# A change to a kernel

A Trainium2 kernel in raw Bass. Each change is traced through the code before it is run; then its result is given, and at the end why.

## The inputs

The reference program's inputs, by name, type and shape:

~~~text
L0_attn_a_x: float32 [2, 1024, 256]
L0_attn_a_Wq: float32 [256, 256]
L0_attn_a_Wk: float32 [256, 64]
L0_attn_a_Wv: float32 [256, 64]
L0_attn_a_Wo: float32 [256, 256]
L0_attn_a_b_out: float32 [256]
L0_attn_b_W_in: float32 [768, 256]
L0_attn_b_b_in: float32 [768]
L0_attn_b_W_out: float32 [256, 256]
L0_attn_b_b_out: float32 [256]
L0_ffn_Wr: float32 [256, 4]
L0_ffn_br: float32 [4]
L0_ffn_Wg: float32 [4, 256, 1024]
L0_ffn_Wu: float32 [4, 256, 1024]
L0_ffn_Wd: float32 [4, 1024, 256]
L1_attn_a_Wq: float32 [256, 256]
L1_attn_a_bq: float32 [256]
L1_attn_a_Wk: float32 [256, 256]
L1_attn_a_bk: float32 [256]
L1_attn_a_Wv: float32 [256, 256]
L1_attn_a_bv: float32 [256]
L1_attn_a_Wo: float32 [256, 256]
L1_attn_a_bo: float32 [256]
L1_attn_b_Wq: float32 [256, 256]
L1_attn_b_bq: float32 [256]
L1_attn_b_Wk: float32 [64, 256]
L1_attn_b_bk: float32 [64]
L1_attn_b_Wv: float32 [64, 256]
L1_attn_b_bv: float32 [64]
L1_attn_b_Wo: float32 [256, 256]
L1_attn_b_bo: float32 [256]
L1_ffn_gate_w: float32 [256, 8]
L1_ffn_w_gate: float32 [8, 256, 176]
L1_ffn_w_up: float32 [8, 256, 176]
L1_ffn_w_down: float32 [8, 176, 256]
L1_ffn_sw_gate: float32 [256, 352]
L1_ffn_sw_up: float32 [256, 352]
L1_ffn_sw_down: float32 [352, 256]
~~~

## The kernel

This version passes the check below. Parts that the changes do not touch are left out, as marked.

~~~python
from contextlib import ExitStack
import concourse.bass as bass
from concourse import mybir
ALU = mybir.AluOpType
ACT = mybir.ActivationFunctionType
AX_X = mybir.AxisListType.X
F32 = mybir.dt.float32
BF16 = mybir.dt.bfloat16
U32 = mybir.dt.uint32
P = 128
D = 256
FT = D // P
NB, SEQ = 2, 1024
NTOK = NB * SEQ
NT = NTOK // P
BT = SEQ // P
NG = NT // 4
# ... lines 18 to 20 left out
GQ = 4
QK_COLS = D + D // GQ
NEG = -1e30
COLS = [(half, j) for half in range(2) for j in range(4 * half + 4)]
STEPS = [(i, j, c) for c, (half, j) in enumerate(COLS) for i in range(max(j, 4 * half), 4 * half + 4)]
LAST_STEP = [max(s for s, step in enumerate(STEPS) if step[2] == c) for c in range(len(COLS))]
GROUPS = [(0,), (1,), (2, 3), (4,), (5,), (6,), (7,), (8,), (9,), (10, 11)]
MAX_STEPS = [(0, i, h) for i in range(4) for h in (0, 2)] + [(1, i, h) for i in range(4, 8) for h in range(GQ)]
SLOTS = 3
# ... lines 30 to 35 stand in the diff
RING_MAX = [k + (k > 2) + (k > 4) + (k > 11) + (k > 13) for k in range(len(MAX_STEPS))]
TURN_MAX1_AT, TURN_OUT1_AT, TURN_OUT0_AT, TURN_MAX0_AT = 3, 7, 17, 20
MAX_AT = [0, 0, 1, 4, 5, 8, 10, 11, 12, 13, 14, 15, 18, 19, 21, 22, 23, 25, 26, 27, 29, 30, 31, 33]
FIRST_TURN_MAX1_AT = 6
FIRST_OWN_AT = [s for s in range(6) for _ in range(2)]
FIRST_MAX_AT = [7, 7, 8, 8, 9, 9, 10, 11, 12, 13, 14, 15, 18, 19, 21, 22, 23, 25, 26, 27, 29, 30, 31, 33]
class Core:
    def __init__(self, nc, ctx):
        self.nc, self.ctx, self.shared, self.counted = nc, ctx, {}, {}
        self.x = self.sb("x_res", [P, NT, D], F32)
        self.yn = self.sb("y_norm", [P, NT, D], F32)
        self.yt = self.sb("y_t", [P, FT, NTOK], F32)
        self.cx_pad = self.sb("ctx", [P, NT * D + D], F32)
        self.cx = self.cx_pad[:, 0:NT * D]
        self.stats = self.sb("ln_stats", [P, NT, 6], F32)
        self.mv = self.sb("ln_mv", [P, NT, 2], F32)
        self.rstd = self.sb("ln_rstd", [P, NT], F32)
        self.vareps = self.sb("ln_vareps", [P, NT], F32)
        self.mhalf = self.sb("minus_half", [P, NT], F32)
# ... lines 55 to 60 stand in the diff
        self.sorted = nc.dram_tensor("sorted_rows", [L1_TILES * P, D], F32, kind="Internal").ap()
        self.results = nc.dram_tensor("result_rows", [L1_TILES * P, D], F32, kind="Internal").ap()
        self.zeros_out = self.sem("zeros_out")
    def sb(self, name, shape, dt):
        return self.ctx.enter_context(self.nc.sbuf_tensor(name, shape, dt))
    def sem(self, name):
        return self.ctx.enter_context(self.nc.semaphore(name))
# ... lines 68 to 71 left out
class Carve:
    def __init__(self, region, at=0):
        self.region, self.at = region, at
    def take(self, free, dt=F32, parts=P):
        n = 1
        for f in free:
            n *= f
        words = n if dt == F32 else (n + 1) // 2
        v = self.region[0:parts, self.at:self.at + words]
        self.at += words
        assert self.at <= self.region.shape[1], self.at
        if dt != F32:
            v = v.bitcast(dt)
        if len(free) == 2:
            v = v.rearrange("p (a b) -> p a b", a=free[0])
        if len(free) == 3:
            v = v.rearrange("p (a b c) -> p a b c", a=free[0], b=free[1])
        return v
# ... lines 90 to 94 left out
        self.sem, self.base = sem, base
    def at(self, n):
        return n + self.base if self.base else n
class Stage:
    def count(self, c, kind, **totals):
        counted = []
        for name, total in totals.items():
            key = f"{kind}_{name}"
# ... lines 103 to 110 left out
    def scalar(self, act): pass
    def tensor(self, pe): pass
    def vector(self, dve): pass
class Start(Stage):
    def __init__(self, c, x, identf, identb):
        self.c, self.x_dram, self.identf, self.identb = c, x, identf, identb
# ... lines 117 to 122 stand in the diff
        x = self.x_dram.rearrange("b (t p) d -> p (b t) d", p=P)
        for g in range(NG):
            sp.dma_start(c.x[:, 4 * g:4 * g + 4, :], x[:, 4 * g:4 * g + 4, :]).then_inc(self.x_in[g], 16)
        sp.dma_start(c.identf[:, :], self.identf).then_inc(self.const_in, 16)
        sp.dma_start(c.identb[:, :], self.identb).then_inc(self.const_in, 16)
# ... lines 128 to 132 left out
    def gpsimd(self, pool):
        c = self.c
        pool.memset(c.mhalf[:, :], -0.5).then_inc(self.consts, 1)
        pool.memset(c.half[:, :], 0.5).then_inc(self.consts, 1)
        pool.memset(self.zeros, 0.0).then_inc(self.consts, 1)
# ... lines 138 to 145 stand in the diff
        self.stat = c.shared_sem("ln_stat")
        self.aggr = c.shared_sem("ln_aggr")
        self.veps = c.shared_sem("ln_veps")
        self.rstd = c.shared_sem("ln_rstd")
        self.norm = c.shared_sem("ln_norm")
        self.turned = c.shared_sem("ln_turned")
        self.yt0 = c.shared_sem("ln_yt0")
        self.yt1 = c.shared_sem("ln_yt1")
    def ready(self, eng, g):
        eng.wait_ge(self.yt0, NG * self.k + g + 1)
        eng.wait_ge(self.yt1, NG * self.k + g + 1)
    def normed(self, eng, t):
        eng.wait_ge(self.norm, NT * self.k + t + 1)
    def vector(self, dve):
# ... lines 160 to 166 left out
        def normalize(g):
            dve.wait_ge(self.rstd, NG * k + g + 1)
            for t in range(4 * g, 4 * g + 4):
                dve.tensor_scalar(c.yn[:, t, :], c.x[:, t, :], c.mv[:, t, 0:1], c.rstd[:, t:t + 1],
                                  ALU.subtract, ALU.mult).then_inc(self.norm, 1)
        def copies(g):
            dve.wait_ge(self.turned, FT * (NG * k + g + 1))
            dve.tensor_copy(c.yt[:, 1, 512 * g:512 * g + 512], c.bank[5 + 2 * (g % 2)][:, :]).then_inc(self.yt1, 1)
# ... lines 175 to 195 left out
    def tensor(self, pe):
        c, k = self.c, self.k
        for g in range(NG):
            self.normed(pe, 4 * g + 3)
            for f in range(FT):
# ... lines 201 to 205 left out
                mm.then_inc(self.turned, 1)
    def scalar(self, act):
        c, k = self.c, self.k
        for g in range(NG):
            act.wait_ge(self.turned, FT * (NG * k + g) + 1)
            act.activation(c.yt[:, 0, 512 * g:512 * g + 512], c.bank[4 + 2 * (g % 2)][:, :],
                           ACT.Copy).then_inc(self.yt0, 1)
class Project(Stage):
    def __init__(self, c, k, source, w, before):
        self.c, self.k, self.source, self.w, self.before = c, k, source, w, before
        self.turned = c.shared_sem("project_turned")
        self.ot0 = c.shared_sem("project_ot0")
        self.ot1 = c.shared_sem("project_ot1")
        self.prod = c.shared_sem("project_prod")
        self.added = c.shared_sem("project_added")
    def tensor(self, pe):
        c, k = self.c, self.k
        def turn(g):
            self.before(pe, g)
            for f in range(FT):
                if g >= 2:
                    pe.wait_ge([self.ot0, self.ot1][f], NG * k + g - 1)
                for q in range(4):
                    mm = pe.transpose(c.bank[4 + 2 * (g % 2) + f][:, P * q:P * q + P],
                                      self.source(4 * g + q, f), c.identf[:, :])
                mm.then_inc(self.turned, 1)
        def multiply(g):
            pe.wait_ge(self.ot0, NG * k + g + 1)
            pe.wait_ge(self.ot1, NG * k + g + 1)
            for q in range(4):
                t = 4 * g + q
                if t >= 4:
                    pe.wait_ge(self.added, NT * k + t - 3)
                for f in range(FT):
                    mm = pe.matmul(c.bank[q][:, 0:D], c.yt[:, f, P * t:P * t + P], self.w(t, f),
                                   start=(f == 0), stop=(f == FT - 1))
                mm.then_inc(self.prod, 1)
# ... lines 243 to 247 left out
    def scalar(self, act):
        c, k = self.c, self.k
        for g in range(NG):
            act.wait_ge(self.turned, FT * (NG * k + g) + 1)
            act.activation(c.yt[:, 0, 512 * g:512 * g + 512], c.bank[4 + 2 * (g % 2)][:, :],
                           ACT.Copy).then_inc(self.ot0, 1)
    def copy(self, dve, g):
        c, k = self.c, self.k
        dve.wait_ge(self.turned, FT * (NG * k + g + 1))
        dve.tensor_copy(c.yt[:, 1, 512 * g:512 * g + 512], c.bank[5 + 2 * (g % 2)][:, :]).then_inc(self.ot1, 1)
    def vector(self, dve):
        self.copy(dve, 0)
    def finish_vector(self, dve, g):
# ... lines 261 to 263 left out
        for t in range(4 * g, 4 * g + 4):
            dve.wait_ge(self.prod, NT * k + t + 1)
# ... lines 266 to 269 left out
    def done(self, eng, g):
        eng.wait_ge(self.added, NT * self.k + 4 * g + 4)
class Attention(Stage):
    def __init__(self, c, name, ln, hd, w, wo, tables, bias, bias_out, mask_q, identb, side_loads, late_loads):
        self.c, self.ln, self.hd = c, ln, hd
        self.nkv = D // GQ // hd
        self.units = NB * self.nkv
        self.scale = float(hd) ** -0.5
# ... lines 278 to 286 left out
        self.q_dram = nc.dram_tensor(name + "_q", [3, NB * D, SEQ], BF16, kind="Internal").ap()
        self.k_dram = nc.dram_tensor(name + "_k", [3, NB * D // GQ, SEQ], BF16, kind="Internal").ap()
# ... lines 289 to 296 left out
        self.vp = [r.take([BT, 32]) for _ in range(SLOTS)]
        self.mparts = [r.take([4, P], BF16) for _ in range(2)]
        self.mneg = [r.take([4, GQ]) for _ in range(2)]
        self.mrest = [r.take([4, GQ]) for _ in range(2)]
        self.mrows = [r.take([512], BF16) for _ in range(2)]
        self.rden = [r.take([4, GQ]) for _ in range(2)]
        yn, yt = Carve(c.yn.rearrange("p t d -> p (t d)")), Carve(c.yt[:, 0, :])
        self.qp_words = [at.take([GQ * SEQ // 2]) for at in (yn, yn, yt)]
        self.qp = [words.bitcast(BF16).rearrange("p (h t) -> p h t", h=GQ) for words in self.qp_words]
        both = r.at
        self.w = r.take([FT, 3 * P])
        self.cos = r.take([BT, hd])
        self.sin = r.take([BT, hd])
        self.bias = r.take([3 * P])
        cx = Carve(c.cx)
# ... lines 312 to 319 stand in the diff
        self.p = [r.take([GQ, 4, P]) for _ in range(P_RING)]
# ... lines 321 to 344 stand in the diff
        with eng.Fori(0, rounds) as k:
            for i in range(1, SLOTS + 1):
                unit(k * SLOTS + i, i % SLOTS, left=ahead)
        for u in range(1 + rounds * SLOTS, self.units):
            unit(u, u % SLOTS, left=self.units - 1 - u)
    def each_unit(self, unit):
        for u in range(self.units):
            unit(u, u % SLOTS, left=self.units - 1 - u)
    def ring_max(self, u, k):
# ... lines 354 to 357 left out
        return u * RING_UNIT + (RING_MAX[k] - 4)
# ... lines 359 to 376 left out
    def in_ring(self, eng, item):
        eng.wait_ge(self.ring.sem, self.ring.at(item + 1))
    def out_of_ring(self, eng, item):
        eng.wait_ge(self.ring_done.sem, self.ring_done.at(item + 1))
    def sync(self, sp):
        d, hd = self.dram, self.hd
        for dst, src in ((self.w, d["w"].rearrange("(f p) n -> p f n", p=P)),
# ... lines 384 to 386 left out
            sp.dma_start(dst, src).then_inc(self.w_in.sem, 16)
        for dst, src in ((self.wo, d["wo"].rearrange("(f p) n -> p f n", p=P)),
                         (self.bias_out, d["bias_out"].partition_broadcast(P)),
                         (self.mq, d["mq"])):
            sp.dma_start(dst, src).then_inc(self.wo_in.sem, 16)
        if self.max_at:
            sp.dma_start(self.mq_low[64:P], d["mq"][0:64, :]).then_inc(self.wo_in.sem, 16)
            sp.dma_start(self.ident_low[64:P], d["identb"][0:64, :]).then_inc(self.wo_in.sem, 16)
        def load(u, slot):
            for at in self.copies:
                row = at
                for a in range(3):
# ... lines 399 to 403 left out
                    sp.dma_start(self.kp[slot][row:row + hd * n, :], self.k_dram[0:n, bass.ds(u * hd, hd), :])\
                        .then_inc(self.k_in.sem, 16)
                    row += hd * n
# ... lines 407 to 410 left out
        for n in range(3 * NG):
            g, f = divmod(n, 3)
            b, at = divmod(512 * g, SEQ)
            rows = P if f < FT else QK_COLS - D
            if f < FT:
                dst = self.q_dram[:, b * D + P * f:b * D + P * f + P, at:at + 512]
            else:
                dst = self.k_dram[:, b * rows:b * rows + rows, at:at + 512]
# ... lines 419 to 435 stand in the diff
            if left > 1:
                self.in_ring(sp, self.ring_max(u + 1, 0))
                load(u + 2, (slot + 2) % SLOTS)
            if left:
                load_max(u + 1, 0, (slot + 1) % SLOTS)
            if isinstance(u, int) and self.side_loads:
                self.side_loads.pop(0)(sp)
        self.every_unit(sp, unit, ahead=2)
# ... lines 444 to 447 left out
    def gpsimd(self, pool):
        c, hd = self.c, self.hd
        self.ln.ready(pool, NG - 1)
        pads = [(parts, 0.0) for parts in self.mparts]
# ... lines 452 to 458 left out
        for n, (rows, value) in enumerate(pads):
            if n == 2 + self.slot_pads * 2:
                pool.wait_ge(self.prod.sem, self.prod.at(NT))
            if n:
                pool.wait_ge(self.pads.sem, self.pads.at(n))
            pool.memset(rows, value).then_inc(self.pads.sem, 1)
        pool.wait_ge(self.pads.sem, self.pads.at(len(pads)))
# ... lines 466 to 470 left out
        def copy_v(u, slot):
            pool.tensor_copy(self.vp[slot][:, :, 0:hd],
                             v_flat[:, bass.ds(u * (BT * hd), BT * hd)].rearrange("p (b d) -> p b d", d=hd))\
                .then_inc(self.vp_in.sem, 1)
        def split_max(u, half):
            neg, rest = self.mneg[half], self.mrest[half]
            part = [self.mparts[half][:, :, GQ * i:GQ * i + GQ] for i in range(3)]
            done = u * 8 + 4 * half
# ... lines 479 to 482 left out
            pool.tensor_copy(part[0], neg).then_inc(self.m_neg.sem, 1)
            pool.wait_ge(self.m_neg.sem, self.m_neg.at(done + 1))
            pool.tensor_tensor(rest, neg, part[0], ALU.subtract).then_inc(self.m_neg.sem, 1)
            pool.wait_ge(self.m_neg.sem, self.m_neg.at(done + 2))
            pool.nop(nofuse=True)
            pool.tensor_copy(part[1], rest).then_inc(self.m_neg.sem, 1)
            pool.wait_ge(self.m_neg.sem, self.m_neg.at(done + 3))
            pool.tensor_tensor(part[2], rest, part[1], ALU.subtract).then_inc(self.m_neg.sem, 1)
            pool.wait_ge(self.m_neg.sem, self.m_neg.at(done + 4))
        def unit(u, slot, left):
            first = isinstance(u, int) and u == 0
# ... lines 494 to 510 left out
        pool.wait_ge(self.v_done.sem, self.v_done.at(NT))
        pool.wait_ge(self.pads.sem, self.pads.at(2 + self.slot_pads * SLOTS))
# ... lines 513 to 515 left out
    def vector(self, dve):
        c, hd = self.c, self.hd
# ... lines 518 to 520 left out
        if hd != 8:
            dve.tensor_tensor(self.cos, self.cos, self.sin, ALU.add).then_inc(self.rotm.sem, 1)
        def rotate(t):
            bt = t % BT
            z = by_head(c.bank[t % 4][:, 0:QK_COLS])
            zv = by_head(c.bank[t % 4][:, QK_COLS:3 * P])
            a, b, out = self.rot[t % 2], self.rotb[t % 2], by_head(self.qk[t % 4])
            aa, bb = by_head(a), by_head(b)
            cos = over(self.cos[:, bt, :], 1, heads)
            v = self.v[:, (t // BT) * self.nkv:(t // BT + 1) * self.nkv, bt, :]
            dve.wait_ge(self.prod.sem, self.prod.at(t + 1))
            if t >= 4:
                dve.wait_ge(self.turned.sem, self.turned.at(3 * (t // 4)))
            if t >= 2:
                dve.wait_ge(self.qk_done.sem, self.qk_done.at(t - 1))
            if hd == 8:
                h = hd // 2
                dve.tensor_tensor(aa, z, cos, ALU.mult).then_inc(self.rotm.sem, 1)
                dve.tensor_tensor(bb[:, :, 0:h], z[:, :, h:hd], over(self.sin[:, bt, 0:h], 1, heads),
# ... lines 540 to 546 stand in the diff
                dve.tensor_tensor(aa, z, by_head(self.bias[:, 0:QK_COLS]), ALU.add).then_inc(self.rotm.sem, 1)
# ... lines 548 to 576 stand in the diff
                n = (i + 1) * P
                bank = self.ring_bank(u, k)
                both = c.psum[:, bank:bank + 2, :]
                if half == 0:
                    src, dst = both[:, :, 0:n], self.mneg[0][:, i, h:h + 2]
                else:
                    src, dst = both.rearrange("p a b -> p (a b)")[:, 0:n], self.mneg[1][:, i - 4, h:h + 1]
# ... lines 584 to 586 left out
                dve.tensor_reduce(dst, src, AX_X, ALU.max, negate=True).then_inc(self.ring_done.sem, 1)
# ... lines 588 to 594 left out
        def normalize(u, half):
            z = c.bank[self.turn_out_bank(u, half)].rearrange("p (i h e) -> p i h e", i=4, e=32)
            at = u * (GQ * hd) + (u // self.nkv) * (BT * D - D) + 4 * half * D
            dst = c.cx_pad[:, bass.ds(at, 4 * D)].rearrange("p (i n) -> p i n", i=4)[:, :, 0:GQ * hd]
            self.in_ring(dve, self.ring_turn_out(u, half))
            dve.reciprocal(self.rden[half], z[:, :, :, hd]).then_inc(self.den.sem, 1)
            dve.wait_ge(self.den.sem, self.den.at(u * 2 + half + 1))
            dve.tensor_tensor(dst.rearrange("p i (h d) -> p i h d", d=hd), z[:, :, :, 0:hd],
                              over(self.rden[half], 3, hd), ALU.mult).then_inc(self.ring_done.sem, 1)
        def unit(u, slot, left):
            first = isinstance(u, int) and u == 0
# ... lines 606 to 623 left out
        maxima(0, 0, 8)
        rows_out(0, 0)
        maxima(0, 8, 12)
        self.each_unit(unit)
        normalize(self.units - 1, 1)
# ... lines 629 to 653 stand in the diff
                self.in_ring(act, self.ring_turn_out(u, 0) if half else self.ring_turn_out(u - 1, 1))
            act.activation(self.acc, c.bank[ACC_BANK][:, :], ACT.Copy).then_inc(self.acc_out.sem, 1)
        def unit(u, slot, left):
            first = isinstance(u, int) and u == 0
            for s, (i, j, col) in enumerate(STEPS):
                act.wait_ge(self.st.sem, self.st.at(u * len(STEPS) + s + 1))
                if not (first and col < P_RING):
                    act.wait_ge(self.pv.sem, self.pv.at(u * len(COLS) + (col + 1 - P_RING)))
                act.activation(self.p[col % P_RING][:, :, i % 4, :],
                               c.bank[ST_BANKS[s % 3]].rearrange("p (h t) -> p h t", h=GQ), ACT.Exp,
                               scale=self.scale).then_inc(self.exp.sem, 1)
                if s == LAG - 1 and not first:
                    acc_out(u - 1, 1)
                if s == 9 + LAG:
                    acc_out(u, 0)
        self.each_unit(unit)
        acc_out(self.units - 1, 1)
# ... lines 671 to 701 stand in the diff
        def max_scores(u, k, slot):
            half, i, h = MAX_STEPS[k]
            qp, kp = self.qp[slot], self.kp[slot]
            if k == 0:
                pe.wait_ge(self.q_in.sem, self.q_in.at((u + 1) * (16 * len(self.terms) * len(self.copies))))
# ... lines 707 to 710 left out
            for b in range(2):
# ... lines 712 to 717 left out
                mm = pe.matmul(bank[:, 0:n], q, kp[lo_row:hi_row, lo:lo + n], start=True, stop=not diag,
                               skip_group_check=True)
                if diag and self.max_at:
                    pe.matmul(bank[:, n - P:n], self.ident_low[64:P], self.mq_low[64:P], start=False, stop=False,
                              skip_group_check=True)
                    mm = pe.matmul(bank[:, n - 64:n], c.identb[64:P, :], self.mq[64:P, 64:P], start=False, stop=True,
                                   skip_group_check=True)
                elif diag:
                    mm = pe.matmul(bank[:, n - P:n], c.identb[:, :], self.mq, start=False, stop=True,
                                   skip_group_check=True)
            mm.then_inc(self.ring.sem, 1)
        def turn_max(u, half):
# ... lines 730 to 734 left out
            mm.then_inc(self.ring.sem, 1)
        def turn_out(u, half):
# ... lines 737 to 741 left out
            mm.then_inc(self.ring.sem, 1)
# ... lines 743 to 754 left out
        def values(u, group, slot, first):
            for col in group:
                half, j = COLS[col]
                if col == 0:
                    pe.wait_ge(self.vp_in.sem, self.vp_in.at(u + 1))
# ... lines 760 to 762 left out
                if j >= 4 * half:
                    pe.wait_ge(self.masked.sem, self.masked.at(u * BT + (j + 1)))
# ... lines 765 to 769 left out
        def unit(u, slot, left):
            first = isinstance(u, int) and u == 0
            for s in range(len(STEPS)):
# ... lines 773 to 781 left out
                if s == (FIRST_TURN_MAX1_AT if first else TURN_MAX1_AT):
                    turn_max(u, 1)
                if s == TURN_OUT1_AT and not first:
# ... lines 785 to 789 left out
                if s in VALUES_AT:
                    if s >= LAG:
                        values(u, VALUES_AT[s], slot, first)
                    elif not first:
                        values(u - 1, VALUES_AT[s], (slot - 1) % SLOTS, False)
        for k in range(8):
            max_scores(0, k, 0)
# ... lines 797 to 803 stand in the diff
    def source(self, t, f):
        return self.c.cx[:, D * t + P * f:D * t + P * f + P]
    def finished(self, pe, g):
        if g == 0:
            self.out_of_ring(pe, RING_UNIT * self.units - 1)
class Routing(Stage):
    def __init__(self, c, kind, ln, experts, top, w, bias, const, carve, **more):
        self.c, self.ln, self.e, self.top, self.dram_w, self.dram_b = c, ln, experts, top, w, bias
# ... lines 812 to 816 left out
        self.weight = [late.take([NT]) for _ in range(top)]
# ... lines 818 to 847 left out
    def sync(self, sp):
# ... lines 849 to 852 left out
        for dst, src in ((self.lower, q["lower"]), (self.ones, q["ones"]),
                         (self.edges, q["edges"].partition_broadcast(P)),
                         (self.numbers, q["numbers"][0:self.tiles].partition_broadcast(P))):
            sp.dma_start(dst, src).then_inc(self.const_in.sem, 16)
    def w_loaded(self, eng):
        eng.wait_ge(self.w_in.sem, self.w_in.at(32 if self.dram_b is not None else 16))
# ... lines 859 to 861 left out
    def tensor(self, pe):
# ... lines 863 to 869 left out
        mm.then_inc(self.prod.sem, 1)
# ... lines 871 to 873 left out
        mm.then_inc(self.prod.sem, 1)
    def scalar(self, act):
        act.wait_ge(self.prod.sem, self.prod.at(1))
        act.activation(self.logits, self.c.bank[2][:, :], ACT.Copy).then_inc(self.logits_set.sem, 1)
        act.wait_ge(self.shifted.sem, self.shifted.at(1))
        act.activation(self.pr, self.z, ACT.Exp).then_inc(self.exp.sem, 1)
# ... lines 880 to 883 left out
    def choose(self, dve):
# ... lines 885 to 889 left out
        dve.wait_ge(self.prod.sem, self.prod.at(2))
# ... lines 891 to 896 left out
        dve.tensor_tensor(self.z, self.z, wide(self.s), ALU.subtract).then_inc(self.shifted.sem, 1)
# ... lines 898 to 919 left out
    def count_before(self, pe):
        e, before = self.e, self.c.bank[3]
        pe.wait_ge(self.const_in.sem, self.const_in.at(64))
        pe.wait_ge(self.hits.sem, self.hits.at(1))
        pe.matmul(before[:, 0:NT * e], self.lower, self.hitb.rearrange("p t e -> p (t e)"), start=True, stop=False,
                  skip_group_check=True)
        pe.matmul(before[:, NT * e:NT * e + e], self.ones, self.hitb[:, NT - 1, :], start=False, stop=False,
                  skip_group_check=True)
# ... lines 928 to 931 left out
    def find_places(self, dve):
        e = self.e
        then = self.then
        before = self.c.bank[3][:, 0:e * (NT + 1)].rearrange("p (t e) -> p t e", e=e)
        dve.wait_ge(self.const_in.sem, self.const_in.at(64))
# ... lines 937 to 965 left out
    def all_scattered(self, eng):
        eng.wait_ge(self.scattered.sem, self.scattered.at(16 * self.top * NT))
# ... lines 968 to 973 left out
    def finish_vector(self, dve, g):
        c = self.c
        dve.wait_ge(self.gathered[g].sem, self.gathered[g].at(64 * self.top))
        for k, done in enumerate(self.added):
            for t in range(4 * g, 4 * g + 4):
                dve.scalar_tensor_tensor(out=c.x[:, t, :], in0=self.back[k][:, t, :], scalar=self.weight[k][:, t:t + 1],
                                         in1=c.x[:, t, :], op0=ALU.mult, op1=ALU.add).then_inc(done.sem, 1)
            dve.wait_ge(done.sem, done.at(4 * g + 4))
    def done(self, eng, g):
        eng.wait_ge(self.added[-1].sem, self.added[-1].at(4 * g + 4))
    def tile_owner(self, pe, k):
        return pe.value_load(self.owner[0:1, bass.ds(k, 1)], min_val=0, max_val=self.e - 1)
class Routed(Routing):
# ... lines 987 to 1002 left out
        self.yt = r.take([FT, P])
# ... lines 1004 to 1034 left out
    def region_free(self, eng):
        eng.wait_ge(self.o_out.sem, self.o_out.at(16 * self.tiles))
    def tensor(self, pe):
# ... lines 1038 to 1047 left out
        def up(k):
            own = self.tile_owner(pe, k)
            pe.wait_ge(self.y_set.sem, self.y_set.at(k + 1))
            for half in range(2):
                for w, bank, done in ((self.wg, c.bank[half], self.gprod), (self.wu, c.bank[2 + half], self.uprod)):
# ... lines 1053 to 1056 left out
                    mm.then_inc(done.sem, 1)
# ... lines 1058 to 1089 left out
    def scalar(self, act):
        super().scalar(act)
        c = self.c
        def out(k, first):
            act.wait_ge(self.down.sem, self.down.at(k + 1))
            if not first:
                act.wait_ge(self.o_out.sem, self.o_out.at(16 * k))
            act.activation(self.o, c.bank[7][:, 0:D], ACT.Copy).then_inc(self.o_set.sem, 1)
        def step(k, first, last):
            for half in range(2):
                act.wait_ge(self.gprod.sem, self.gprod.at(2 * k + half + 1))
                act.activation(self.g[:, 512 * half:512 * half + 512], c.bank[half][:, :], ACT.Silu)\
                    .then_inc(self.silu.sem, 1)
            if not first:
                out(k - 1, isinstance(k, int) and k == 1)
            act.wait_ge(self.h_turned.sem, self.h_turned.at(2 * k + 1))
            act.activation(self.ht[:, 0:4, :].rearrange("p j t -> p (j t)"), c.bank[4][:, :], ACT.Copy)\
                .then_inc(self.ht0.sem, 1)
        step(0, True, False)
        step(1, False, False)
        with act.Fori(2, self.tiles - 1) as k:
            step(k, False, False)
        step(self.tiles - 1, False, True)
        out(self.tiles - 1, False)
    def vector(self, dve):
# ... lines 1115 to 1117 left out
        def set_y(k):
            dve.wait_ge(self.y_turned.sem, self.y_turned.at(k + 1))
            dve.tensor_copy(self.yt.rearrange("p f t -> p (f t)"), c.bank[6][:, 0:D]).then_inc(self.y_set.sem, 1)
# ... lines 1121 to 1134 left out
class TopTwo(Routing):
# ... lines 1136 to 1153 left out
        take = lambda free: [r.take(free) for _ in range(RING)]
        self.y, self.yt, self.g, self.h = take([D]), take([FT, P]), take([self.hidden]), take([2 * P])
# ... lines 1156 to 1198 left out
    def region_free(self, eng):
        for slot in self.o_out:
            eng.wait_ge(slot.sem, slot.at(16 * (self.tiles // RING)))
# ... lines 1202 to 1209 left out
    def tensor(self, pe):
# ... lines 1211 to 1225 left out
        def shared_down(n):
# ... lines 1227 to 1231 left out
            for q in range(4):
                mm = pe.matmul(c.bank[4 + q // 2][:, D * (q % 2):D * (q % 2) + D], self.sh[n % 3][0:m, P * q:P * q + P],
                               w.sd[0:m, j, :], start=(j == 0 and q % 2 == 0), stop=(j == w.shared_tiles - 1),
                               skip_group_check=True)
# ... lines 1236 to 1282 left out
    def scalar(self, act):
        super().scalar(act)
        c, w = self.c, self.weights
        def shared_silu(n):
            m = w.rows(n % w.shared_tiles)
            act.wait_ge(self.s_prod.sem, self.s_prod.at(n + 1))
            if n >= 2:
                act.wait_ge(self.s_mul.sem, self.s_mul.at(n - 1))
            act.activation(self.sg[n % 2][0:m, :], c.bank[6 * (n % 2)][0:m, :], ACT.Silu).then_inc(self.s_silu.sem, 1)
        def silu(i, j, k):
            act.wait_ge(self.gu.sem, self.gu.at(k + 1))
            act.activation(self.g[j], self.gu_bank[j][:, 0:self.hidden], ACT.Silu).then_inc(self.silu.sem, 1)
        def out(i, j, k):
            act.wait_ge(self.down.sem, self.down.at(k + 1))
            if not (isinstance(i, int) and i == 0):
                act.wait_ge(self.o_out[j].sem, self.o_out[j].at(16 * i))
            act.activation(self.o[j], self.o_bank, ACT.Copy).then_inc(self.o_set.sem, 1)
        def step(i, j, k, left):
            if left >= 1:
                silu(*self.later(i, j, 1))
            if not (isinstance(k, int) and k == 0):
                out(*self.later(i, j, -1))
        m = w.shared_tiles
        for n in range(2 * m):
            shared_silu(n)
        silu(0, 0, 0)
        self.every_tile(act, step)
        out(self.tiles // RING - 1, RING - 1, self.tiles - 1)
        for n in range(2 * m, 4 * m):
            shared_silu(n)
    def vector(self, dve):
# ... lines 1314 to 1330 left out
        def set_y(i, j, k):
            dve.wait_ge(self.y_turned.sem, self.y_turned.at(k + 1))
            dve.tensor_copy(self.yt[j].rearrange("p f t -> p (f t)"), self.y_bank[j]).then_inc(self.y_set.sem, 1)
# ... lines 1334 to 1354 left out
class KeyedSum(Stage):
    def __init__(self, c, name, ln, w, bias, cos, sin, wo, bias_out):
        self.c, self.ln = c, ln
# ... lines 1358 to 1373 left out
        (self.w_in, self.prod, self.lin, self.v_done, self.cosm, self.sinm, self.rot, self.square, self.root,
         self.floor, self.rec, self.kv, self.sums, self.scaled, self.xy, self.biased, self.one) = (
            c.sem(f"{name}_{n}") for n in
            "w_in prod lin v_done cosm sinm rot square root floor rec kv sums scaled xy biased one".split())
    def sync(self, sp):
        w, bias, cos, sin, wo, bias_out = self.dram
        for dst, src in ((self.w, w.rearrange("(f p) n -> p f n", p=P)), (self.bias, bias.partition_broadcast(P)),
# ... lines 1381 to 1384 left out
            sp.dma_start(dst, src).then_inc(self.w_in, 16)
    def gpsimd(self, pool):
# ... lines 1387 to 1394 left out
        def root(b):
            s = slice(b * BT, b * BT + BT)
            pool.wait_ge(self.square, (b + 1) * BT)
# ... lines 1398 to 1409 left out
    def tensor(self, pe):
        c = self.c
        pe.wait_ge(self.w_in, 96)
        for g in range(NG):
            self.ln.ready(pe, g)
            for t in range(4 * g, 4 * g + 4):
                if t >= 2:
                    pe.wait_ge(self.lin, 2 * (t - 1))
                    pe.wait_ge(self.v_done, t - 1)
# ... lines 1419 to 1422 left out
                mm.then_inc(self.prod, 1)
        pe.wait_ge(self.one, 1)
        for b in range(NB):
            pe.wait_ge(self.kv, (b + 1) * BT)
# ... lines 1427 to 1431 left out
    def scalar(self, act):
        c = self.c
        self.ln.ready(act, NG - 1)
        for t in range(NT):
            act.wait_ge(self.rot, 2 * t + 2)
            if t:
                act.wait_ge(self.square, t)
            act.activation(c.bank[6][:, 0:D], self.k[:, t, :], ACT.Square,
                           accum_out=self.ss[:, t:t + 1]).then_inc(self.square, 1)
    def vector(self, dve):
        c = self.c
        dve.wait_ge(self.w_in, 96)
        cx = c.cx[:, :].rearrange("p (t d) -> p t d", d=D)
# ... lines 1445 to 1454 left out
        for t in range(NT):
            kv, q = c.bank[2 * (t % 2)], c.bank[2 * (t % 2) + 1]
            bt = t % BT
            dve.wait_ge(self.prod, t + 1)
            dve.tensor_tensor(cx[:, t, :], q[:, 0:D], self.bias[:, 0:D], ALU.add).then_inc(self.lin, 1)
# ... lines 1460 to 1462 left out
            dve.tensor_tensor(c.yn[:, t, :], kv[:, D:2 * D], self.bias[:, 2 * D:3 * D], ALU.add).then_inc(self.v_done, 1)
# ... lines 1464 to 1474 left out
            if t == BT + 1:
                dve.wait_ge(self.v_done, BT)
                product(0)
        dve.wait_ge(self.v_done, NT)
# ... lines 1479 to 1489 left out
    def finished(self, pe, g):
        if g == 0:
            pe.wait_ge(self.rot, 2 * NT)
            pe.wait_ge(self.scaled, NB * FT)
class LinearAttention(Stage):
    HEAD = 16
    EPS = 1e-6
    def __init__(self, c, name, ln, wq, wkv, bq, bkv, wo, bo, decay, block, member, at):
        self.c, self.ln = c, ln
# ... lines 1499 to 1518 left out
        (self.w_in, self.qprod, self.q_done, self.kvprod, self.k_lin, self.v_done, self.k_done, self.one,
         self.sums, self.bd_done, self.outp, self.dn, self.rc, self.rd, self.o_done, self.biased) = (
            c.sem(f"{name}_{n}") for n in
            "w_in qprod q_done kvprod k_lin v_done k_done one sums bd_done outp dn rc rd o_done biased".split())
    def sync(self, sp):
        wq, wkv, bq, bkv, wo, bo, decay, block, member = self.dram
        for dst, src in ((self.wq, wq.rearrange("(f p) n -> p f n", p=P)),
# ... lines 1526 to 1529 left out
            sp.dma_start(dst, src).then_inc(self.w_in, 16)
# ... lines 1531 to 1538 left out
    def tensor(self, pe):
        c, nh = self.c, self.nh
        pe.wait_ge(self.w_in, self.W_IN)
        for g in range(NG):
# ... lines 1543 to 1550 left out
            for t in range(4 * g, 4 * g + 4):
                if t >= 2:
                    pe.wait_ge(self.k_lin, t - 1)
                    pe.wait_ge(self.v_done, t - 1)
# ... lines 1555 to 1576 left out
    def scalar(self, act):
        c = self.c
        act.wait_ge(self.w_in, self.W_IN)
        for g in range(NG):
            for o in range(FT):
                act.wait_ge(self.qprod, FT * g + o + 1)
                act.activation(self.qt[:, o, 512 * g:512 * g + 512], c.bank[o][:, :], ACT.Relu,
                               bias=self.bq[:, o:o + 1]).then_inc(self.q_done, 1)
# ... lines 1585 to 1644 left out
class SharedWeights(Stage):
    def __init__(self, c, name, wgu, wd, sg, su, sd):
        self.ln = None
# ... lines 1648 to 1660 left out
    def rows(self, j):
        return min(P, self.shared - P * j)
    def sync(self, sp):
# ... lines 1664 to 1667 left out
        rest = self.hidden - P
        by_expert = lambda v: v.rearrange("p (e d) -> p e d", d=D)
        for dst, src in ((self.sg, sg.rearrange("(f p) n -> p f n", p=P)), (self.su, su.rearrange("(f p) n -> p f n", p=P)),
                         (self.sd[:, 0:full, :], sd[0:full * P, :].rearrange("(j p) n -> p j n", p=P)),
                         (self.sd[0:self.shared - full * P, full, :], sd[full * P:, :]),
                         (self.wgu, wgu.rearrange("(f p) n -> p f n", p=P)),
                         (by_expert(self.wd0), wd[:, 0:P, :].rearrange("e p d -> p e d")),
                         (by_expert(self.wd1)[0:rest], wd[:, P:, :].rearrange("e p d -> p e d"))):
# ... lines 1676 to 1687 left out
        self.c, self.out, self.before, self.out_done = c, out, before, c.sem("out_done")
# ... lines 1689 to 1700 left out
def build(nc, t, out):
    with ExitStack() as ctx:
# ... lines 1703 to 1721 left out
        def attention(name, hd, w, wo, tables, bias, bias_out, side_loads=(), late_loads=()):
# ... lines 1723 to 1767 left out
        def _(sp):
# ... lines 1769 to 1771 left out
        def _(pool):
# ... lines 1773 to 1775 left out
        def _(act):
# ... lines 1777 to 1779 left out
        def _(pe):
# ... lines 1781 to 1783 left out
        def _(dve):
# ... lines 1785 to 1851 left out
~~~

## The check

Each version is built for the chip and then run in the instruction-level simulator with its race detector on. The run must end, and the outputs must be finite and agree with the reference within bounds. A version can fail by a data race, a semaphore race, a deadlock, NaN or inf, wrong values, a read of memory that it has not written, or a refusal by the build. The simulator fills memory that was never written with NaN and refuses most reads of bytes that still belong to an earlier tile.

## Change 1, to the kernel above

~~~diff
--- before.py
+++ after.py
@@ -30,6 +30,7 @@
 ST_BANKS, ACC_BANK = (4, 5, 7), 6
 LAG = 3
 P_RING = 4
+PARTS = 5
 P_AT = 16384
 VALUES_AT = {(LAST_STEP[g[-1]] + LAG) % len(STEPS): g for g in GROUPS}
 RING_UNIT = len(MAX_STEPS) + 4
@@ -55,6 +56,7 @@
         self.half = self.sb("plus_half", [P, NT], F32)
         self.identf = self.sb("identf", [P, P], F32)
         self.identb = self.sb("identb", [P, P], BF16)
+        self.minus = self.sb("minus_identb", [P, P], BF16)
         self.region = {"w": self.sb("region_w", [P, 24576], F32), "a": self.sb("region_a", [P, 11450], F32)}
         self.psum = ctx.enter_context(nc.psum_tensor("psum", [P, 8, 512], F32))
         self.bank = [self.psum[:, i, :] for i in range(8)]
@@ -117,6 +119,7 @@
         self.x_in = [c.sem(f"x_in{g}") for g in range(NG)]
         self.const_in = c.sem("const_in")
         self.consts = c.sem("consts_set")
+        self.minus_set = c.sem("minus_set")
         self.zeros = c.cx_pad[:, NT * D:NT * D + D]
     def sync(self, sp):
         c = self.c
@@ -138,8 +141,12 @@
         pool.wait_ge(self.consts, 3)
     def finish_vector(self, dve, g):
         dve.wait_ge(self.x_in[g], 16)
+    def scalar(self, act):
+        act.wait_ge(self.const_in, 32)
+        act.activation(self.c.minus[:, :], self.c.identb[:, :], ACT.Copy, scale=-1.0).then_inc(self.minus_set, 1)
     def tensor(self, pe):
         pe.wait_ge(self.const_in, 32)
+        pe.wait_ge(self.minus_set, 1)
 class LayerNorm(Stage):
     def __init__(self, c, k, before):
         self.c, self.k, self.before = c, k, before
@@ -312,8 +319,7 @@
         self.rot = [cx.take([QK_COLS]) for _ in range(2)]
         self.rotb = [cx.take([QK_COLS]) for _ in range(2)]
         self.qk = [cx.take([QK_COLS]) for _ in range(4)]
-        self.rest = [cx.take([512]) for _ in range(2)]
-        self.parts = [r.take([3, 512], BF16) for _ in range(3)]
+        self.parts = [at.take([3, 512], BF16) for at in (r, r, r, cx, cx)]
         r = Carve(c.region["a"], both)
         self.acc = r.take([512])
         r = Carve(c.region["w"], P_AT)
@@ -321,24 +327,22 @@
         u = self.units
         self.slot_pads = 3 if self.max_at else 5
         (self.w_in, self.wo_in, self.q_in, self.k_in, self.prod, self.rotm, self.qk_done, self.v_done,
-         self.turned, self.part1, self.rest_done, self.part2, self.part3, self.parts_out0, self.parts_out1, self.parts_out2,
+         self.turned, self.part1, self.less1, self.part2, self.less2, self.part3, *self.parts_out,
          self.pads, self.vp_in, self.ring, self.ring_done, self.m_neg, self.m_in0, self.m_in1,
          self.st, self.exp, self.masked, self.pv, self.acc_out, self.den, self.biased) = \
             self.count(c, "attn", w_in=64, wo_in=16 * (5 if self.max_at else 3),
             q_in=16 * len(self.terms) * len(self.copies) * u, k_in=48 * len(self.copies) * u, prod=NT, rotm=3 * NT if hd == 8 else NT + 1,
-            qk_done=NT, v_done=NT, turned=3 * NG, part1=3 * NG, rest_done=3 * NG, part2=3 * NG, part3=3 * NG,
-            parts_out0=16 * NG, parts_out1=16 * NG, parts_out2=16 * NG, pads=2 + self.slot_pads * SLOTS, vp_in=u, ring=RING_UNIT * u,
+            qk_done=NT, v_done=NT, turned=3 * NG, part1=3 * NG, less1=3 * NG, part2=3 * NG,
+            less2=3 * NG, part3=3 * NG, **{f"parts_out{i}": 16 * self.stores(3 * NG, i) for i in range(PARTS)}, pads=2 + self.slot_pads * SLOTS, vp_in=u, ring=RING_UNIT * u,
             ring_done=RING_UNIT * u, m_neg=8 * u, m_in0=16 * u, m_in1=16 * u,
             st=len(STEPS) * u, exp=len(STEPS) * u, masked=BT * u, pv=len(COLS) * u, acc_out=2 * u, den=2 * u,
             biased=NT)
-        self.parts_out = [self.parts_out0, self.parts_out1, self.parts_out2]
         self.m_in = [self.m_in0, self.m_in1]
-    def all_parts_out(self, eng):
-        for s in self.parts_out:
-            eng.wait_ge(s.sem, s.at(16 * NG))
-    def first_parts_out(self, eng):
-        for s in self.parts_out:
-            eng.wait_ge(s.sem, s.at(16 * NG // NB))
+    def stores(self, n, i):
+        return len(range(i, n, PARTS))
+    def parts_stored(self, eng, n):
+        for i, s in enumerate(self.parts_out):
+            eng.wait_ge(s.sem, s.at(16 * self.stores(n, i)))
     def every_unit(self, eng, unit, ahead=1):
         unit(0, 0, left=self.units - 1)
         rounds = (self.units - 1 - ahead) // SLOTS
@@ -419,17 +423,17 @@
             sp.wait_ge(self.part1.sem, self.part1.at(n + 1))
             sp.wait_ge(self.part2.sem, self.part2.at(n + 1))
             sp.wait_ge(self.part3.sem, self.part3.at(n + 1))
-            sp.dma_start(dst.rearrange("a f t -> f a t"), self.parts[n % 3][0:rows, :, :])\
-                .then_inc(self.parts_out[n % 3].sem, 16)
+            sp.dma_start(dst.rearrange("a f t -> f a t"), self.parts[n % PARTS][0:rows, :, :])\
+                .then_inc(self.parts_out[n % PARTS].sem, 16)
             if n == 3 * NG // NB - 1:
-                self.first_parts_out(sp)
+                self.parts_stored(sp, n + 1)
                 sp.wait_ge(self.pads.sem, self.pads.at(2 + self.slot_pads * 2))
                 load(0, 0)
         sp.wait_ge(self.q_in.sem, self.q_in.at(16 * len(self.terms) * len(self.copies)))
         sp.wait_ge(self.k_in.sem, self.k_in.at(48 * len(self.copies)))
         load(1, 1)
         load_max(0, 0, 0)
-        self.all_parts_out(sp)
+        self.parts_stored(sp, 3 * NG)
         sp.wait_ge(self.pads.sem, self.pads.at(2 + self.slot_pads * SLOTS))
         def unit(u, slot, left):
             load_max(u, 1, slot)
@@ -540,7 +544,6 @@
                                   ALU.mult).then_inc(self.rotm.sem, 1)
                 dve.tensor_tensor(bb[:, :, h:hd], z[:, :, 0:h], over(self.sin[:, bt, h:hd], 1, heads),
                                   ALU.mult).then_inc(self.rotm.sem, 1)
-                dve.tensor_copy(v, zv).then_inc(self.v_done.sem, 1)
                 dve.wait_ge(self.rotm.sem, self.rotm.at(3 * t + 3))
                 dve.tensor_tensor(out, aa, bb, ALU.add).then_inc(self.qk_done.sem, 1)
             else:
@@ -548,29 +551,8 @@
                 dve.tensor_tensor(v, zv, by_head(self.bias[:, QK_COLS:3 * P]), ALU.add).then_inc(self.v_done.sem, 1)
                 dve.wait_ge(self.rotm.sem, self.rotm.at(t + 2))
                 dve.tensor_tensor(out, aa, cos, ALU.mult).then_inc(self.qk_done.sem, 1)
-        def of(n):
-            rows = P if n % 3 < FT else QK_COLS - D
-            return c.bank[4 + n % 4][0:rows, :], self.parts[n % 3][0:rows], self.rest[n % 2][0:rows]
-        def cut_first(n):
-            z, parts, rest = of(n)
-            dve.wait_ge(self.part1.sem, self.part1.at(n + 1))
-            if n >= 2:
-                dve.wait_ge(self.part3.sem, self.part3.at(n - 1))
-            dve.tensor_tensor(rest, z, parts[:, 0, :], ALU.subtract).then_inc(self.rest_done.sem, 1)
-        def cut_second(n):
-            z, parts, rest = of(n)
-            dve.wait_ge(self.part2.sem, self.part2.at(n + 1))
-            dve.tensor_tensor(parts[:, 2, :], rest, parts[:, 1, :], ALU.subtract).then_inc(self.part3.sem, 1)
-        for g in range(NG + 1):
-            if g < NG:
-                for t in range(4 * g, 4 * g + 4):
-                    rotate(t)
-            if g:
-                for i in range(4):
-                    if i < 3:
-                        cut_first(3 * (g - 1) + i)
-                    if i:
-                        cut_second(3 * (g - 1) + i - 1)
+        for t in range(NT):
+            rotate(t)
         def maxima(u, k0, k1):
             for k in range(k0, k1):
                 half, i, h = MAX_STEPS[k]
@@ -629,25 +611,46 @@
         dve.wait_ge(self.biased.sem, self.biased.at(NT))
     def scalar(self, act):
         c = self.c
-        def first(n):
+        def copy_v(t):
+            act.wait_ge(self.prod.sem, self.prod.at(t + 1))
+            act.activation(self.v[:, (t // BT) * self.nkv:(t // BT + 1) * self.nkv, t % BT, :],
+                           c.bank[t % 4][:, QK_COLS:3 * P].rearrange("p (n d) -> p n d", d=self.hd), ACT.Copy)\
+                .then_inc(self.v_done.sem, 1)
+        def part(n, i, ready, done):
             rows = P if n % 3 < FT else QK_COLS - D
-            act.wait_ge(self.turned.sem, self.turned.at(n + 1))
-            if n >= 3:
-                act.wait_ge(self.parts_out[n % 3].sem, self.parts_out[n % 3].at(16 * (n // 3)))
-            act.activation(self.parts[n % 3][0:rows, 0, :], c.bank[4 + n % 4][0:rows, :], ACT.Copy)\
-                .then_inc(self.part1.sem, 1)
-        def second(n):
-            rows = P if n % 3 < FT else QK_COLS - D
-            act.wait_ge(self.rest_done.sem, self.rest_done.at(n + 1))
-            act.activation(self.parts[n % 3][0:rows, 1, :], self.rest[n % 2][0:rows], ACT.Copy)\
-                .then_inc(self.part2.sem, 1)
-        for g in range(NG):
-            for i in range(4):
-                if i < 3:
-                    first(3 * g + i)
-                if i:
-                    second(3 * g + i - 1)
-        self.all_parts_out(act)
+            act.wait_ge(ready.sem, ready.at(n + 1))
+            if i == 0 and n >= PARTS:
+                stored = self.parts_out[n % PARTS]
+                act.wait_ge(stored.sem, stored.at(16 * (n // PARTS)))
+            act.activation(self.parts[n % PARTS][0:rows, i, :], c.bank[4 + n % 4][0:rows, :], ACT.Copy)\
+                .then_inc(done.sem, 1)
+        def part1(n):
+            part(n, 0, self.turned, self.part1)
+        def part2(n):
+            part(n, 1, self.less1, self.part2)
+        def part3(n):
+            part(n, 2, self.less2, self.part3)
+        for g in range(NG + 1):
+            n = 3 * (g - 1)
+            for q in range(4):
+                if g < NG and self.hd == 8:
+                    copy_v(4 * g + q)
+                if g > 1 and q == 0:
+                    part3(n - 1)
+                if g and q == 0:
+                    part1(n)
+                    part1(n + 1)
+                if g and q == 1:
+                    part1(n + 2)
+                    part2(n)
+                if g and q == 2:
+                    part2(n + 1)
+                    part3(n)
+                if g and q == 3:
+                    part2(n + 2)
+                    part3(n + 1)
+        part3(3 * NG - 1)
+        self.parts_stored(act, 3 * NG)
         def acc_out(u, half):
             act.wait_ge(self.pv.sem, self.pv.at(u * len(COLS) + (len(COLS) if half else 4)))
             if not (isinstance(u, int) and u == 0 and half == 0):
@@ -671,31 +674,57 @@
     def tensor(self, pe):
         c, hd = self.c, self.hd
         pe.wait_ge(self.w_in.sem, self.w_in.at(64))
-        def turn(g):
+        def multiply(t):
+            if t % 4 == 0:
+                self.ln.ready(pe, t // 4)
+            if t >= 4:
+                pe.wait_ge(self.rotm.sem, self.rotm.at(3 * (t - 3) if hd == 8 else t - 2))
+                pe.wait_ge(self.v_done.sem, self.v_done.at(t - 3))
+            for f in range(FT):
+                mm = pe.matmul(c.bank[t % 4][:, 0:3 * P], c.yt[:, f, P * t:P * t + P], self.w[:, f, :],
+                               start=(f == 0), stop=(f == FT - 1))
+            mm.then_inc(self.prod.sem, 1)
+        def turn(n):
+            g, f = divmod(n, 3)
+            rows = P if f < FT else QK_COLS - D
             pe.wait_ge(self.qk_done.sem, self.qk_done.at(4 * g + 4))
-            self.ln.ready(pe, NG - 1)
-            for f in range(3):
-                n = 3 * g + f
-                rows = P if f < FT else QK_COLS - D
-                if n >= 4:
-                    pe.wait_ge(self.rest_done.sem, self.rest_done.at(n - 3))
-                for q in range(4):
-                    mm = pe.transpose(c.bank[4 + n % 4][0:rows, P * q:P * q + P],
-                                      self.qk[q][:, P * f:P * f + rows], c.identf[:, :])
-                mm.then_inc(self.turned.sem, 1)
-        for g in range(NG):
-            self.ln.ready(pe, g)
-            for t in range(4 * g, 4 * g + 4):
-                if t >= 4:
-                    pe.wait_ge(self.rotm.sem, self.rotm.at(3 * (t - 3) if hd == 8 else t - 2))
-                    pe.wait_ge(self.v_done.sem, self.v_done.at(t - 3))
-                for f in range(FT):
-                    mm = pe.matmul(c.bank[t % 4][:, 0:3 * P], c.yt[:, f, P * t:P * t + P], self.w[:, f, :],
-                                   start=(f == 0), stop=(f == FT - 1))
-                mm.then_inc(self.prod.sem, 1)
-            if g:
-                turn(g - 1)
-        turn(NG - 1)
+            if n < 4:
+                self.ln.ready(pe, NG - 1)
+            else:
+                pe.wait_ge(self.part3.sem, self.part3.at(n - 3))
+            for q in range(4):
+                mm = pe.transpose(c.bank[4 + n % 4][0:rows, P * q:P * q + P],
+                                  self.qk[q][:, P * f:P * f + rows], c.identf[:, :])
+            mm.then_inc(self.turned.sem, 1)
+        def less(n, i, part, done):
+            rows = P if n % 3 < FT else QK_COLS - D
+            pe.wait_ge(part.sem, part.at(n + 1))
+            pe.matmul(c.bank[4 + n % 4][0:rows, :], c.minus[0:rows, 0:rows], self.parts[n % PARTS][0:rows, i, :],
+                      start=False, stop=True, skip_group_check=True).then_inc(done.sem, 1)
+        def less1(n):
+            less(n, 0, self.part1, self.less1)
+        def less2(n):
+            less(n, 1, self.part2, self.less2)
+        for g in range(NG + 1):
+            n = 3 * (g - 1)
+            for q in range(4):
+                if g < NG:
+                    multiply(4 * g + q)
+                if g > 1 and q == 0:
+                    less2(n - 1)
+                if g and q == 0:
+                    turn(n)
+                    turn(n + 1)
+                if g and q == 1:
+                    turn(n + 2)
+                    less1(n)
+                if g and q == 2:
+                    less1(n + 1)
+                    less2(n)
+                if g and q == 3:
+                    less1(n + 2)
+                    less2(n + 1)
+        less2(3 * NG - 1)
         pe.wait_ge(self.v_done.sem, self.v_done.at(NT))
         pe.wait_ge(self.rotm.sem, self.rotm.at(3 * NT if hd == 8 else NT + 1))
         pe.wait_ge(self.wo_in.sem, self.wo_in.at(16 * (5 if self.max_at else 3)))
@@ -797,7 +826,7 @@
         turn_max(0, 0)
         for k in range(8, 12):
             max_scores(0, k, 0)
-        pe.wait_ge(self.rest_done.sem, self.rest_done.at(3 * NG))
+        pe.wait_ge(self.part3.sem, self.part3.at(3 * NG))
         self.each_unit(unit)
         values(self.units - 1, GROUPS[-1], (self.units - 1) % SLOTS, False)
         turn_out(self.units - 1, 1)
~~~

### Trace

1. Hunks in order.
- Constants: `PARTS = 5`.
- Core: new `minus` tile, [128,128] BF16, 256 bytes per partition.
- Start: semaphore `minus_set`. ScalarE writes `minus` as `identb * -1`. PE waits for it.
- Attention init: `rest` is gone and `parts` has five buffers, two of them in `cx`.
- Semaphores: `rest_done` becomes `less1`/`less2`, and `parts_out` becomes five. `parts_stored` replaces two wait helpers.
- sync: store index `n % PARTS`.
- vector: loses the hd == 8 V copy, `cut_first` and `cut_second`.
- scalar: gains `copy_v` and parts 1 to 3, all read from banks 4 to 7.
- tensor: split into `multiply`, `turn` and `less`. `less` subtracts by a matmul with `start=False`.
- Before the units, PE waits `part3`.

2. Space in `cx`. `rot` 2*320, `rotb` 2*320 and `qk` 4*320 give 2560 words. A `parts` buffer is 3*512 BF16 = 768 words, and two make 1536. The sum is 4096 = NT*D, so the assert in `take` holds exactly. Printed SBUF in bytes: 49152 for x, yn and yt, 17408 for cx, 768 for the LN tiles and constants, 1024 for the three identities, 98304 and 45800 for the regions. That is 212456, under about 208 KiB. The visible sum fits.

3. Is `minus` set before use? `act.wait_ge(self.const_in, 32)` covers both identity DMAs, and the activation increments `minus_set`. PE's `pe.wait_ge(self.minus_set, 1)` precedes every `less`. For K rows the operand is `minus[0:64, 0:64]`, BF16 against BF16 parts on partitions 0 to 63. Legal operands.

4. Store counts. For n=12, `stores` gives 3,3,2,2,2 (buffer 0: n=0,5,10; buffer 1: 1,6,11). Part1 of n=5 waits buffer 0 at 16; n=10 waits 32. At n=5 sync waits `parts_stored(6)`: 32,16,16,16,16, all issued by then. Each buffer's store n+5 is issued only after part1(n+5), which waited for store n, so no two DMAs fill one count together.

5. Could the cx buffers still be read by a store when `normalize` writes ctx? ScalarE runs `self.parts_stored(act, 3 * NG)` before any `acc_out`. A turned output depends on the accumulator copied out, and DVE's `in_ring(... ring_turn_out)` follows. The body of `turn_out` is left out, but its purpose needs `acc`. No fault appears here.

6. Deadlock, first trips. g=0: PE multiplies 0..3, ACT copies V 0..3, and DVE rotates 0..3. g=1: PE multiply(4) needs tile 0's rotm and V. turn(0), turn(1) need qk_done 4. Then multiply(5), turn(2), less1(0), which needs part1(0); ACT emits that in its q=0 after copy_v(4), which needs prod 5, already issued. q=2: less1(1), less2(0). ACT's q=1 part2(0) needs less1(0). q=3: less1(2), less2(1), with ACT part2(1) in q=2. DVE rotate(4) needs turned 3, given after multiply(5).

7. Middle trip, g=2, n=3: multiply(8) needs rotate(4). less2(2) needs part2(2), issued by ACT in the previous q=3. turn(3) has n<4. turn(4) waits part3 at 1 (part3(0), previous q=2). turn(5) waits part3(1), previous q=3. At the end less2(11) waits part2(11), and part3(11) follows it. No cycle arises.

8. Banks 4 to 7: is every same-bank pair ordered? part1 waits `turned`, less1 waits part1, part2 waits less1, less2 waits part2, part3 waits less2, and turn(n+4) waits part3(n). PE and ACT alternate by completion semaphores. Ordered.

9. Banks 0 to 3 in the hd == 8 path. ACT `copy_v` waits only `prod.at(t + 1)` and reads `c.bank[t % 4][:, QK_COLS:3 * P]`. DVE `rotate(t)` waits the same count and reads columns 0..319 of that bank. Nothing orders the two reads. The Trainium skill's PSUM page says a ScalarE read and a VectorE read of one bank and quadrant collide even at disjoint columns. This is a genuine hazard; whether the detector reports a read against a read is not shown. Reuse of the bank is guarded by both `rotm` and `v_done`.

10. Does `start=False` really subtract from the transposed values? In `turn`, four `pe.transpose` calls write columns 0..127, 128..255, 256..383 and 384..511 of one bank. No call passes a start flag, and nothing is accumulated by them. If each is a group of its own, each carries first_mm. The PSUM page states that first_mm clears the bits of the whole 2 KiB bank on the written quadrants, and leaves the data. An fp32 transpose then sets the bits on its own columns.

11. Follow n=0 on that basis. After q=3 only columns 384..511 have their bits set. Columns 0..383 hold z with bits clear. part1 = bf16(z) is correct everywhere, because ACT reads data and not bits. less1 then covers all 512 columns: 384..511 become z - p1, but 0..383 are overwritten by -p1 and their bits are set.

12. Continue. In columns 0..383 part2 = bf16(-p1) = -p1. less2 now accumulates: -p1 + p1 = 0. part3 = 0. The three stored parts sum to p1 - p1 + 0 = 0 for three token tiles out of four, in both Q and K. Only the fourth tile has the right split. The numbers are finite, and the softmax becomes near uniform over those keys. The same happens for n=1..11, since every `turn` ends with the q=3 transpose.

13. Is the premise closed by a printed line? The call's default flag is not printed. Elsewhere the kernel opens a shared bank once with `start=(j == 0 and q % 2 == 0)`, while `turn` has no such form. The old path read the bank only by ACT and DVE, so bits were irrelevant to it. With no start at all the transposes would accumulate over stale bits on reuse of the bank, which the old kernel could not have survived. So each transpose either starts a group or always overwrites, and the first clears its neighbours' bits.

14. Weighing. Semaphores, space and order on banks 4 to 7 close. Two findings stand: the missing accumulate bits on columns 0..383 of each transposed bank, which occurs on every schedule, and the unordered ACT/DVE reads of banks 0 to 3, which depends on overlap and on the detector counting two reads. The first ranks higher. The forecast is finite wrong outputs from Q and K that cancel to zero in three tiles of four.

Verdict before the run: it gives wrong values (chance of passing: 27 in 100).

### Result

The version failed with a data race.

~~~text
PsumBankConflict: PSUM bank conflict (core 0): Activation READ(psum) and the earlier DVE READ(psum) both use PSUM bank 0, partitions 0-31, and nothing orders them: the earlier instruction is DVE instruction #55 and engine Activation is only synchronized with DVE instructions through #50.
Prior Instruction I-18038 : DVE TensorTensor out=[dt.float32@ctx_set+644:[[4352, 128], [8, 40], [1, 4]]] in=[dt.float32@psum_set:[[4096, 128], [8, 40], [1, 4]], dt.float32@region_a_set+6244:[[11450, 128], [0, 40], [1, 4]]] op=AluOpType.mult  update:S[attn_rotm]++1
Current Instruction I-3006 : ACT Activation wait:S[attn_prod]>=1 out=[dt.float32@region_a_set+512:[[11450, 128], [64, 8], [1, 8]]] in=[dt.float32@psum_set+320:[[4096, 128], [1, 64]], 0, 1, 0] func=ActivationFunctionType.Copy  update:S[attn_v_done]++1
~~~

## Trying a fix

Step 9 found it: DVE #55 is a `rotate` multiply reading bank 0, and I-3006 is `copy_v(0)` reading columns from 320, gated only by `attn_prod>=1`. Activation knows DVE through #50. `copy_v(t)` must wait for all three rotation reads, `attn_rotm` at 3t+3.

~~~diff
--- before.py
+++ after.py
@@ -614,4 +614,5 @@
         def copy_v(t):
             act.wait_ge(self.prod.sem, self.prod.at(t + 1))
+            act.wait_ge(self.rotm.sem, self.rotm.at(3 * t + 3))
             act.activation(self.v[:, (t // BT) * self.nkv:(t // BT + 1) * self.nkv, t % BT, :],
                            c.bank[t % 4][:, QK_COLS:3 * P].rearrange("p (n d) -> p n d", d=self.hd), ACT.Copy)\
~~~

Every DVE read of bank `t % 4` now precedes the V copy, and `multiply(t + 4)` still waits for both engines. No cycle shows: `rotate(4g)` needs `turn(3g - 1)`, which uses parts issued in the previous trip, before `copy_v(4g)`. The larger risk is the hidden second fault of steps 10 to 12: if each transpose clears its bank's written bits, `less1` overwrites three quarters of the columns and values come out wrong. Chance of passing: 50 in 100.

The patched version gave wrong values.

~~~text
output 0 (2, 1024, 256): relative error 4.531e-01 (under 2e-2 is asked for); farthest at (0, 358, 121): -22.169353485107422 for 30.995849609375
~~~

### A second try, on top of the first

The bank conflict of the first try is gone; the run now ends and shows the wrong values it hid. The error is 4.531e-01 against 2e-2, farthest at token 358, in tile 2 of its group. `turn` fills one bank with four `pe.transpose` calls. Each one likely starts its own group, clearing the bank's written bits and setting only its own 128 columns. `less1`, with `start=False`, then subtracts in columns 384 to 511 but overwrites columns 0 to 383 with -p1; `less2` adds p1 and gives 0, so the stored parts sum to zero for tiles 0 to 2. The new accumulation in `less` set this off. A repair that leaves the subtraction alone must leave all 512 bits set over z: identity matmuls, with `start` on the first only, do so.

~~~diff
--- before.py
+++ after.py
@@ -695,6 +695,7 @@
                 pe.wait_ge(self.part3.sem, self.part3.at(n - 3))
             for q in range(4):
-                mm = pe.transpose(c.bank[4 + n % 4][0:rows, P * q:P * q + P],
-                                  self.qk[q][:, P * f:P * f + rows], c.identf[:, :])
+                mm = pe.matmul(c.bank[4 + n % 4][0:rows, P * q:P * q + P],
+                               self.qk[q][:, P * f:P * f + rows], c.identf[:, :],
+                               start=(q == 0), stop=(q == 3), skip_group_check=True)
             mm.then_inc(self.turned.sem, 1)
         def less(n, i, part, done):
~~~

The product of `qk[q]` transposed and the identity is the same block. The first matmul clears the bits of the written quadrants; the other three find them clear, overwrite and set them, so both `less` matmuls accumulate everywhere. No wait, count or space changes. The risks are rounding in an fp32 matmul, small beside 2e-2, and a different cause of the error, such as the scale on `ACT.Copy` for `minus`. Chance of passing: 83 in 100.

The patched version passed the check.

The run confirms the two hunks together, not on a chip. The first alone ended in wrong values; the second, never run alone, leaves the reads unordered. The patch cures both faults. The V copy gives up running beside the rotation multiplies of its own tile, and later ScalarE work waits behind it. It is not settled whether the first-only `start` or leaving transpose mode cured the values: both changed, and the default of `pe.transpose` is unprinted.

## Why change 1 failed

The race rests on a rule from the message and the Trainium skill's PSUM page: two engines' accesses to one bank and quadrant need an order, even when both only read, and in disjoint columns. Before the change both reads sat on VectorE's one in-order queue. A chip could be harmed too: the page measured overlapping ScalarE and VectorE reads raising `PSUM_COLLISION`, with mostly wrong data. Whether these two instructions overlap on a chip was not run.

The wrong values fit a second rule of that page. A matmul without `first_mm` adds only where the written bit is set, and `first_mm` clears the bits of the whole bank on the quadrants it writes, while the data stays. If TensorE writes blocks side by side in one bank and quadrant by matmuls or fp32 transposes, and a later matmul is to add to all of them, a start may be on the first block only. Before the change ScalarE and VectorE did the splitting. They read data and ignore the bits, so it did not matter which bits `turn` left set.

The trace in hindsight. Step 9 found the exact pair, but left open that "whether the detector reports a read against a read is not shown". The result does report it, and counts it as a data race. Step 14 called the race dependent on overlap. Harm on a chip is, but the missing order exists on every schedule, because nothing makes `copy_v` wait for the multiplies. It is also met at t=0, before any Q or K transpose of `turn`, while wrong values show only in the output comparison. So the verdict named the fault that the check reaches second.

Step 1 says "all read from banks 4 to 7"; that holds for the three parts but not for `copy_v`, which reads banks 0 to 3, as step 9 has it.

Steps 10 to 12 named a fault that the two later runs agree with, though they do not prove the clearing of bits: with the reads ordered, the values were still wrong, and the patched version, which opens each bank with `start=(q == 0)`, passed. The start default of `pe.transpose` remains unprinted. Step 13 still overreaches as an argument: a transpose that merely overwrites need not clear its neighbours' bits. The byte total, store counts and loop trips of steps 2, 4, 6 and 7 recount correctly.

To carry over. When a PSUM read moves from VectorE to ScalarE, list every access that another engine makes to that bank and quadrant, reads included, and find a wait or a chain of waits ordering each pair. A shared wait on the producing matmul does not order the two readers, even over disjoint columns. When a matmul is made to accumulate onto blocks written earlier, check that the written bits are set over all of those blocks: a start on a later block clears the bits of the earlier ones in the same bank and quadrants.
